# A change to a kernel

A Trainium2 kernel in Tile for eight cores. Each change is traced through the code before it is run; then its result is given, and at the end why.

## The inputs

From the reference program:

~~~python
kernel_name = 'mk_prb_d2_jaxref_r8_2960ca'
~~~

The reference program's inputs, by name, type and shape, before any split over the cores:

~~~text
L0_attn_hidden_states: bfloat16 [8, 256, 512]
L0_attn_qkv_w: bfloat16 [12288, 512]
L0_attn_out_w: bfloat16 [512, 4096]
L0_attn_gate_w: bfloat16 [4096, 512]
L0_attn_norm_w: bfloat16 [4096]
L0_ffn_router_w: bfloat16 [512, 16]
L0_ffn_router_b: bfloat16 [16]
L0_ffn_router_bias: bfloat16 [16]
L0_ffn_ew1: bfloat16 [16, 512, 128]
L0_ffn_eb1: bfloat16 [16, 128]
L0_ffn_ew2: bfloat16 [16, 512, 128]
L0_ffn_eb2: bfloat16 [16, 128]
L0_ffn_ew3: bfloat16 [16, 128, 512]
L0_ffn_eb3: bfloat16 [16, 512]
L0_ffn_sw1: bfloat16 [512, 256]
L0_ffn_sb1: bfloat16 [256]
L0_ffn_sw2: bfloat16 [512, 256]
L0_ffn_sb2: bfloat16 [256]
L0_ffn_sw3: bfloat16 [256, 512]
L0_ffn_sb3: bfloat16 [512]
L1_attn_Wqkv: bfloat16 [512, 384]
L1_attn_bqkv: bfloat16 [384]
L1_attn_Wo: bfloat16 [128, 512]
L1_attn_bo: bfloat16 [512]
L1_ffn_A: bfloat16 [64, 16, 512]
L1_ffn_B: bfloat16 [64, 512, 16]
L1_ffn_Wr: bfloat16 [64, 512]
~~~

## The kernel

This version passes the check below. Parts that the changes do not touch are left out, as marked.

~~~python
import numpy as np
import ml_dtypes
import concourse.bass as bass
from concourse import mybir
from concourse.masks import make_identity
from concourse.libnrt import PhysicalAddress, get_dma_mask_from_physical, logical_to_physical_core_id
BF = mybir.dt.bfloat16
F32 = mybir.dt.float32
AF = mybir.ActivationFunctionType
ALU = mybir.AluOpType
AX = mybir.AxisListType
RG = [list(range(8))]
ALL = ("core_a", "core_b", "hbm")
NE = 16
def input_shard_spec():
    return {
        "L0_attn_hidden_states": (ALL, None, None),
        "L0_attn_qkv_w": (ALL, None),
        "L0_attn_out_w": (None, ALL),
        "L0_attn_gate_w": (ALL, None),
        "L0_attn_norm_w": (ALL,),
    }
def _decay_table():
    heads, block_layers = 32, 32
    base = 1.0 / 2.0 ** (8.0 / heads)
    factor = 1.0 - 1 / (block_layers - 1 + 1e-05) + 1e-05
    slope = base ** (np.arange(heads, dtype=np.float64) + 1.0) * factor
    j = np.arange(128)[:, None]
    i = np.arange(128)[None, :]
    d0 = np.where(i >= j, np.exp(-slope[:, None, None] * np.maximum(i - j, 0)), 0.0)
    d1 = np.exp(-slope[:, None, None] * (128 + i - j))
    t = np.stack([d0, d1], axis=1)
    t = t.reshape(8, 4, 2, 128, 128).transpose(0, 3, 1, 2, 4)
    return np.ascontiguousarray(t).astype(ml_dtypes.bfloat16)
def _slot_table():
    t = np.zeros((16, 33), np.float32)
    t[:, 0:16] = np.arange(16)[:, None] < np.arange(16)[None, :]
    t[:, 16:32] = np.arange(16)[None, :]
    t[:, 32] = np.arange(16)
    return t.astype(ml_dtypes.bfloat16)
def kernel(tc, ins, outs):
    nc = tc.nc
    V, S, G, T, SY = nc.vector, nc.scalar, nc.gpsimd, nc.tensor, nc.sync
    x = ins["L0_attn_hidden_states"]
    out = outs[0]
    stab_d = nc.inline_tensor(_slot_table(), name="slot_tab")
    decay = nc.inline_tensor(_decay_table(), name="decay_tab")
    from contextlib import ExitStack
    with ExitStack() as es:
        P = lambda name, bufs=1: es.enter_context(tc.sbuf_pool(name=name, bufs=bufs))
        cst = P("cst")
        sb = P("sb")
        wk = P("wk", 2)
        wexp = P("wexp", 3)
        ps = es.enter_context(tc.psum_pool(name="ps", bufs=3))
        def pj():
            return ps.tile([128, 512], F32, name="pj", tag="pj", bufs=3)
        def pjT():
            return ps.tile([128, 1024], BF, name="pjT", tag="pj", bufs=3)
        xo = sb.tile([128, 2, 512], BF, name="xo")
        wnat = sb.tile([128, 12, 512], BF, name="wnat", tag="u16")
# ... lines 62 to 70 stand in the diff
        ones1 = cst.tile([128, 1], BF, name="ones1")
        V.memset(ones1[:], 1.0)
        onesb = cst.tile([16, 16], BF, name="onesb")
        V.memset(onesb[:], 1.0)
        mhalf = cst.tile([128, 1], F32, name="mhalf")
        V.memset(mhalf[:], -0.5)
        er = [sb.tile([128, 8 * 514], BF, name=f"er{t}") for t in range(2)]
        kv1 = sb.tile([128, 4, 4, 512], BF, name="kv1")
        rcv0 = sb.tile([128, 8, 514], BF, name="rcv0")
        every = [er[t][:, 0:4096].rearrange("p (r k i) -> p r k i", r=8, k=4) for t in range(2)]
        rcv = [rcv0[:], er[0][:].rearrange("p (r f) -> p r f", r=8)]
        allo = [kv1[:, 2 * t:2 * t + 2].rearrange("p a b d -> p (a b) d") for t in range(2)]
        cc = es.enter_context(tc.collective(replica_groups=RG, shared_outs=[er[0][:], er[1][:], rcv0[:], kv1[:]], sems=7))
        def layernorm(src, dst):
            st = wk.tile([128, 6], F32, name="lnst", tag="lnst")
            V.bn_stats(st[:], src)
            mv, rs = ln_tail(st[:])
            V.tensor_scalar(dst, src, mv[:, 0:1], rs[:], op0=ALU.subtract, op1=ALU.mult)
        def ln_tail(st):
            mv = wk.tile([128, 2], F32, name="lnmv", tag="lnmv")
            rs = wk.tile([128, 1], F32, name="lnrs", tag="lnrs")
            V.bn_aggr(mv[:], st)
            V.tensor_scalar(mv[:, 1:2], mv[:, 1:2], 1e-5, None, op0=ALU.add)
            G.tensor_tensor(rs[:], mv[:, 1:2], mhalf[:], op=ALU.pow)
            return mv, rs
# ... lines 96 to 102 stand in the diff
                T.transpose(pt[:, k * 128:(k + 1) * 128], xn[t][:, k::4], ident[:])
            V.tensor_copy(xnT[:, t].rearrange("p k i -> p (k i)"), pt[:, 0:512])
# ... lines 105 to 112 stand in the diff
        mask = sb.tile([128, 4, 2, 128], BF, name="mask")
        pid = nc.sync.partition_id()
        V.tensor_copy(mask[0:1, 0, 0, 0:1], xnT[0:1, 0, 0, 0:1])
        SY.dma_start(out=mask[:], in_=decay[bass.ds(pid, 1)].rearrange("o j h k i -> (o j) h k i"))
# ... lines 117 to 122 stand in the diff
        SY.dma_start(out=rbb[:, 0, :], in_=ins["L0_ffn_router_b"].rearrange("(o e) -> o e", o=1).broadcast_to([128, 16]))
        SY.dma_start(out=rbb[:, 1, :], in_=ins["L0_ffn_router_bias"].rearrange("(o e) -> o e", o=1).broadcast_to([128, 16]))
        rows = sb.tile([16, 128], BF, name="rows")
        V.memset(rows[:], 0.0)
        SY.dma_start(out=rows[0:4, :], in_=ins["L0_attn_norm_w"].rearrange("(a b) -> a b", b=128))
        SY.dma_start(out=rows[4:6, :], in_=ins["L0_ffn_sb1"].rearrange("(a b) -> a b", b=128))
        SY.dma_start(out=rows[6:8, :], in_=ins["L0_ffn_sb2"].rearrange("(a b) -> a b", b=128))
        SY.dma_start(out=rows[8:11, :], in_=ins["L1_attn_bqkv"].rearrange("(a b) -> a b", b=128))
        stab = sb.tile([16, 33], BF, name="stab")
        SY.dma_start(out=stab[:], in_=stab_d[:, :])
        eb12 = sb.tile([16, 2, 128], BF, name="eb12")
        SY.dma_start(out=eb12[:, 0, :], in_=ins["L0_ffn_eb1"][:, :])
        SY.dma_start(out=eb12[:, 1, :], in_=ins["L0_ffn_eb2"][:, :])
        sw12 = sb.tile([128, 2, 4, 256], BF, name="sw12", tag="sw12")
        SY.dma_start(out=sw12[:, 0], in_=ins["L0_ffn_sw1"].rearrange("(p k) e -> p k e", k=4))
        SY.dma_start(out=sw12[:, 1], in_=ins["L0_ffn_sw2"].rearrange("(p k) e -> p k e", k=4))
        sw3 = sb.tile([128, 2, 512], BF, name="sw3")
        SY.dma_start(out=sw3[:], in_=ins["L0_ffn_sw3"].rearrange("(c p) e -> p c e", p=128))
        eb3 = sb.tile([16, 512], BF, name="eb3")
        SY.dma_start(out=eb3[:], in_=ins["L0_ffn_eb3"][:, :])
# ... lines 143 to 150 stand in the diff
        wo = sb.tile([128, 4, 512], BF, name="wo")
        cols = cst.tile([128, 16], F32, name="cols")
        nws = cst.tile([128, 4], F32, name="nws")
        eng = [0]
        def evac(o, i):
            eng[0] ^= 1
            if eng[0]:
                S.copy(o, i)
# ... lines 159 to 171 stand in the diff
                    for k in range(4):
# ... lines 173 to 178 stand in the diff
                for c in range(2):
                    for k in range(4):
                        T.transpose(pt[:, (c * 4 + k) * 128:(c * 4 + k + 1) * 128], gnat[:, hh * 2 + c, k::4], ident[:])
                evac(wg[:, 2 * hh:2 * hh + 2].rearrange("p a k o -> p (a k o)"), pt[:])
                yield
            pt = pjT()
            T.transpose(pt[:, 0:16], rows[:], ident[0:16, 0:16])
            V.tensor_copy(cols[:], pt[:, 0:16])
            V.tensor_scalar(nws[:], cols[:, 0:4], 0.5, None, op0=ALU.mult)
            for h in range(4):
                pt = pjT()
                for m in range(4):
                    T.transpose(pt[:, m * 128:(m + 1) * 128], onat[:, m, h * 128:(h + 1) * 128], ident[:])
                V.tensor_scalar(wo[:, h, :], pt[:, 0:512], nws[:, h:h + 1], None, op0=ALU.mult)
                yield
        kT = [[sb.tile([128, 4, 512], BF, name=f"kT{c}")[:] for c in range(2)], [kv1[:, c] for c in range(2)]]
        vt = [[sb.tile([128, 4, 512], BF, name=f"vt{c}")[:] for c in range(2)], [kv1[:, 2 + c] for c in range(2)]]
        snd = [None, None]
        def proj_steps(p, c, st):
            rhs = [every[p][:, 4 * c:4 * c + 4, k, :] for k in range(4)]
# ... lines 199 to 228 stand in the diff
                for jc in range(p + 1):
                    psc = ps.tile([128, 512], F32, name="sc", tag="sc", bufs=2)
                    for b in range(4):
                        T.matmul(psc[:, b * 128:(b + 1) * 128], lhsT=kT[jc][c][:, h, b * 128:(b + 1) * 128],
                                 rhs=qT[:, h, b * 128:(b + 1) * 128], start=True, stop=True)
                    sm_t = wk.tile([128, 4, 128], BF, name="smt", tag=f"smt{jc}", bufs=2)
                    mk = mask[:, h, p - jc, :].rearrange("p (o i) -> p o i", o=1).broadcast_to([128, 4, 128])
# ... lines 236 to 241 stand in the diff
                        T.matmul(pat[:, b * 128:(b + 1) * 128], lhsT=vt[jc][c][:, b, h * 128:(h + 1) * 128],
                                 rhs=sms[jc][:, b, :], start=(jc == 0), stop=(jc == p))
                V.scalar_tensor_tensor(gd_t[:, h, :], gs[:, h, :], 1.0, pat[:], op0=ALU.add, op1=ALU.mult)
                sq = wk.tile([128, 512], BF, name="sq", tag="sq")
                S.activation(sq[:], pat[:], AF.Square)
                yield
                for b in range(4):
                    T.matmul(pss[:, b * 4 + h:b * 4 + h + 1], lhsT=sq[:, b * 128:(b + 1) * 128], rhs=ones1[:],
                             start=True, stop=True)
            sst = wk.tile([128, 4, 1], F32, name="sst", tag="sst")
            V.tensor_reduce(sst[:].rearrange("p b o -> p (b o)"), pss[:, 0:16].rearrange("p (b h) -> p b h", h=4),
                            axis=AX.X, op=ALU.add)
            hi = snd[p][:, 4 * c:4 * c + 4, 512:513]
# ... lines 255 to 264 stand in the diff
            cc.wait_inc(cc.sems[2 + p], inc, acquire=[rcv0[:] if p == 0 else er[0][:]])
        def weave(*gens):
            live = list(gens)
            while live:
                for g in list(live):
                    for _ in range(g[1]):
                        try:
                            next(g[0])
                        except StopIteration:
                            live.remove(g)
                            break
        def chain(*gens):
            for g in gens:
                yield from g
        gT = sb.tile([16, 2, 128], BF, name="gT")
        selb = sb.tile([16, 16], BF, name="selb")
        idi = sb.tile([1, 17], mybir.dt.int32, name="idi")
        bsl = sb.tile([128, 32], F32, name="bsl")
        def router_steps():
            for t in range(2):
                pr = pj()
                for k in range(4):
                    T.matmul(pr[:, 0:16], lhsT=xnT[:, t, k, :], rhs=rwt[:, k, :], start=(k == 0), stop=(k == 3))
                yield
                lg = wk.tile([128, 16], F32, name="lg", tag="lg")
                V.tensor_tensor(lg[:], pr[:, 0:16], rbb[:, 0, :], op=ALU.add)
                mx = wk.tile([128, 1], F32, name="mx", tag="mx")
                V.tensor_reduce(mx[:], lg[:], axis=AX.X, op=ALU.max, negate=True)
                ex = wk.tile([128, 16], F32, name="ex", tag="ex")
                sm = wk.tile([128, 1], F32, name="sm", tag="sm")
                S.activation(ex[:], lg[:], AF.Exp, bias=mx[:], accum_out=sm[:])
                rsm = wk.tile([128, 1], F32, name="rsm", tag="rsm")
                V.reciprocal(rsm[:], sm[:])
                sc = wk.tile([128, 16], F32, name="scr", tag="scr")
                V.scalar_tensor_tensor(sc[:], ex[:], rsm[:], rbb[:, 1, :], op0=ALU.mult, op1=ALU.add)
                gm = wk.tile([128, 8], F32, name="gm", tag="gm")
                V.memset(gm[:, 4:8], -3e38)
                V.tensor_reduce(gm[:, 0:4], sc[:].rearrange("p (g e) -> p g e", g=4), axis=AX.X, op=ALU.max)
                g8 = wk.tile([128, 8], F32, name="g8", tag="g8")
                V.max(g8[:], gm[:])
                pen = wk.tile([128, 4], F32, name="pen", tag="pen")
                V.tensor_scalar(pen[:], gm[:, 0:4], g8[:, 1:2], -3e38, op0=ALU.is_lt, op1=ALU.mult)
                sel = wk.tile([128, 16], F32, name="sel", tag="sel")
                V.tensor_tensor(sel[:].rearrange("p (g e) -> p g e", g=4), sc[:].rearrange("p (g e) -> p g e", g=4),
                                pen[:].rearrange("p (g o) -> p g o", o=1).broadcast_to([128, 4, 4]), op=ALU.add)
                s8 = wk.tile([128, 8], F32, name="s8", tag="s8")
                V.max(s8[:], sel[:])
                gt = wk.tile([128, 16], BF, name="gt", tag="gt")
                V.scalar_tensor_tensor(gt[:], sel[:], s8[:, 1:2], sc[:], op0=ALU.is_ge, op1=ALU.mult)
                yield
                pt = pjT()
                T.transpose(pt[0:16, 0:128], gt[:], ident[:])
                V.tensor_copy(gT[:, t, :], pt[0:16, 0:128])
            gTf = gT[:].rearrange("e t i -> e (t i)")
            nz = wk.tile([16, 256], BF, name="nz", tag="nz", bufs=1)
            cnt = wk.tile([16, 1], F32, name="cnt", tag="cnt", bufs=1)
            V.tensor_scalar(nz[:], gTf, 0.0, None, op0=ALU.not_equal, op1=ALU.add, accum_out=cnt[:])
            flag = wk.tile([16, 1], BF, name="flag", tag="flag", bufs=1)
            V.tensor_scalar(flag[:], cnt[:], 0.5, None, op0=ALU.is_gt)
            yield
            pm = pj()
            T.matmul(pm[0:16, 0:1], lhsT=stab[:, 0:16], rhs=flag[:], start=True, stop=True)
            T.matmul(pm[0:16, 1:2], lhsT=onesb[:], rhs=flag[:], start=True, stop=True)
            pms = wk.tile([16, 2], F32, name="pms", tag="pms", bufs=1)
            V.tensor_copy(pms[:], pm[0:16, 0:2])
            dd = wk.tile([16, 3], F32, name="dd", tag="dd", bufs=1)
            V.scalar_tensor_tensor(dd[:, 0:1], pms[:, 0:1], -2.0, pms[:, 1:2], op0=ALU.mult, op1=ALU.add)
            V.tensor_tensor(dd[:, 1:2], dd[:, 0:1], stab[:, 32:33], op=ALU.add)
            V.scalar_tensor_tensor(dd[:, 2:3], flag[:], 0.5, dd[:, 1:2], op0=ALU.is_lt, op1=ALU.mult)
            pos = wk.tile([16, 1], F32, name="pos", tag="pos", bufs=1)
            V.tensor_tensor(pos[:], dd[:, 2:3], pms[:, 0:1], op=ALU.add)
            V.tensor_scalar(selb[:], stab[:, 16:32], pos[:], None, op0=ALU.is_equal)
            yield
            pm = pj()
# ... lines 339 to 341 left out
            yield
            pm = pj()
# ... lines 344 to 346 left out
        base = [sb.tile([128, 512], F32, name=f"base{t}") for t in range(2)]
        for t in range(2):
            G.tensor_tensor(base[t][:], xo[:, t, :], brow[:, 0, :], op=ALU.add)
# ... lines 350 to 352 left out
        why = "slot order is a permutation of 0..15"
        def up(i, s, L, b1, b2):
            ph = pj()
            for w in range(2):
                for k in range(4):
                    T.matmul(ph[:, w * 256:(w + 1) * 256], lhsT=L(w, k), rhs=xnT[:, :, k, :], start=(k == 0), stop=(k == 3))
            s1 = wk.tile([128, 256], BF, name="s1", tag="s1", bufs=2)
            S.activation(s1[:], ph[:, 0:256], AF.Silu, bias=b1)
            if s is not None:
                pg = ps.tile([128, 512], F32, name="sc", tag="sc", bufs=2)
                T.matmul(pg[:, 0:256], lhsT=selb[:, s:s + 1].broadcast_to([16, 128]), rhs=gT[:].rearrange("e t i -> e (t i)"),
                         start=True, stop=True)
                s1g = wk.tile([128, 256], BF, name="s1g", tag="s1g", bufs=2)
                V.tensor_tensor(s1g[:], s1[:], pg[:, 0:256], op=ALU.mult)
            else:
                s1g = s1
            V.scalar_tensor_tensor(hga[:, i, :], ph[:, 256:512], b2, s1g[:], op0=ALU.add, op1=ALU.mult)
        def routed_up(i, s):
# ... lines 371 to 373 left out
            SY.dma_start(out=w12[:, 0], in_=ins["L0_ffn_ew1"][bass.ds(e, 1)].rearrange("o (p k) i -> (o p) k i", k=4))
            SY.dma_start(out=w12[:, 1], in_=ins["L0_ffn_ew2"][bass.ds(e, 1)].rearrange("o (p k) i -> (o p) k i", k=4))
            SY.dma_start(out=w3a[:, i, :], in_=ins["L0_ffn_ew3"][bass.ds(e, 1)].rearrange("o p i -> (o p) i"))
            up(i, s, lambda w, k: w12[:, w, k, :], bsl[:, s:s + 1], bsl[:, 16 + s:17 + s])
        def more(lo, hi):
            for s in range(lo, hi):
                routed_up(s - lo, s)
            for t in range(2):
                py = pj()
                for i in range(hi - lo):
                    T.matmul(py[:], lhsT=hga[:, i, t * 128:(t + 1) * 128], rhs=w3a[:, i, :], start=(i == 0), stop=(i == hi - lo - 1))
                V.tensor_tensor(base[t][:], py[:], base[t][:], op=ALU.add)
        def shared_steps():
            for c in range(2):
                up(NS + c, None, lambda w, k: sw12[:, w, k, c * 128:(c + 1) * 128], cols[:, 4 + c:5 + c], cols[:, 6 + c:7 + c])
                yield
        def expert_steps():
            for s in range(NS):
                routed_up(s, s)
                yield
            for t in range(2):
                py = pj()
                for c in range(2):
                    T.matmul(py[:], lhsT=hga[:, NS + c, t * 128:(t + 1) * 128], rhs=sw3[:, c, :], start=(c == 0), stop=False)
                T.matmul(py[:], lhsT=gT[:, t, :], rhs=eb3[:], start=False, stop=False)
                for s in range(NS):
                    T.matmul(py[:], lhsT=hga[:, s, t * 128:(t + 1) * 128], rhs=w3a[:, s, :], start=False, stop=(s == NS - 1))
                V.tensor_tensor(base[t][:], py[:], base[t][:], op=ALU.add)
                yield
        def rare_experts():
            nact = nc.values_load(idi[0:1, 16:17], min_val=0, max_val=16, skip_runtime_bounds_check_because="a count of 16 flags")
            with tc.If(nact > NS):
                more(NS, NS + 2)
                with tc.If(nact > NS + 2):
                    more(NS + 2, NS + 6)
                    more(NS + 6, NE)
        L1 = {}
        def l1_weights():
            w1o = sb.tile([128, 2048], BF, name="w1o", tag="sw12")
            L1["wq"] = w1o[:, 0:1536].rearrange("p (k e) -> p k e", k=4)
            L1["wo"] = w1o[:, 1536:2048]
            SY.dma_start(out=L1["wq"], in_=ins["L1_attn_Wqkv"].rearrange("(k p) e -> p k e", k=4))
            SY.dma_start(out=L1["wo"], in_=ins["L1_attn_Wo"][:, :])
            wrn = sb.tile([64, 512], BF, name="wrn", tag="xn0")
            SY.dma_start(out=wrn[:], in_=ins["L1_ffn_Wr"][:, :])
            an = []
            for rb, tg in enumerate(("gnat", "onat")):
                a = sb.tile([128, 4, 512], BF, name=f"anat{rb}", tag=tg)
                for z in range(2):
                    SY.dma_start(out=a[z * 64:(z + 1) * 64], in_=ins["L1_ffn_A"][:, z * 8 + rb * 4:z * 8 + rb * 4 + 4, :])
                an.append(a)
            bsb = sb.tile([128, 8192], BF, name="bsb", tag="u16")
            bn = ins["L1_ffn_B"].rearrange("k d r -> k (d r)")
            SY.dma_start(out=bsb[0:64, :], in_=bn)
            SY.dma_start(out=bsb[64:128, 0:8184], in_=bn[:, 8:8192])
            L1["bv"] = bsb[:].rearrange("p (d r) -> p d r", r=16)
            aT = sb.tile([128, 4, 8, 128], BF, name="aT")
            L1["aT"] = aT
            for rb in range(2):
                for kk in range(2):
                    pt = pjT()
                    for j in range(2):
                        for r in range(4):
                            T.transpose(pt[:, (j * 4 + r) * 128:(j * 4 + r + 1) * 128], an[rb][:, r, (kk * 2 + j) * 128:(kk * 2 + j + 1) * 128], ident[:])
                    for j in range(2):
                        evac(aT[:, kk * 2 + j, rb * 4:rb * 4 + 4].rearrange("p r o -> p (r o)"), pt[:, j * 512:(j + 1) * 512])
                    yield
            wrT = sb.tile([128, 4, 64], BF, name="wrT")
            L1["wr"] = wrT
            pt = pjT()
            for k in range(4):
                T.transpose(pt[:, k * 64:(k + 1) * 64], wrn[:, k * 128:(k + 1) * 128], ident[0:64, 0:64])
            evac(wrT[:].rearrange("p k o -> p (k o)"), pt[:, 0:256])
# ... lines 447 to 453 stand in the diff
            pas = []
            for z in range(2):
                pa = pj()
                for r in range(8):
                    T.matmul(pa[:, 0:256], lhsT=ident[:], rhs=rcv[t][:, r, z * 256:(z + 1) * 256],
                             start=(r == 0), stop=(r == 7))
                pas.append(pa)
            ss = wk.tile([128, 1], F32, name="ss", tag="ss")
            V.tensor_reduce(ss[:], rcv[t][:, :, 512:514], axis=AX.XY, op=ALU.add)
            rr = wk.tile([128, 1], F32, name="rr", tag="rr")
            V.tensor_scalar(ss[:], ss[:], 1.0 / 4096, 1e-5, op0=ALU.mult, op1=ALU.add)
            G.tensor_tensor(rr[:], ss[:], mhalf[:], op=ALU.pow)
            yield
            st = wk.tile([128, 2, 6], F32, name="lnst2", tag="lnst2")
            for z in range(2):
                bz = base[t][:, z * 256:(z + 1) * 256]
                V.scalar_tensor_tensor(bz, pas[z][:, 0:256], rr[:], bz, op0=ALU.mult, op1=ALU.add)
                V.bn_stats(st[:, z, :], bz)
            xn1 = wk.tile([128, 512], BF, name="xn1", tag="xn1")
            mv, rs = ln_tail(st[:])
            xT = wk.tile([128, 4, 128], BF, name="xT", tag="xT")
            xT1[t] = xT
            for z in range(2):
                V.tensor_scalar(xn1[:, z * 256:(z + 1) * 256], base[t][:, z * 256:(z + 1) * 256], mv[:, 0:1], rs[:],
                                op0=ALU.subtract, op1=ALU.mult)
            G.tensor_tensor(base[t][:], base[t][:], brow[:, 1, :], op=ALU.add)
            yield
            for z in range(2):
                pt = pjT()
                for k in range(2):
                    kk = 2 * z + k
                    T.transpose(pt[:, k * 128:(k + 1) * 128], xn1[:, kk * 128:(kk + 1) * 128], ident[:])
                (S.copy if z == 0 else V.tensor_copy)(xT[:, 2 * z:2 * z + 2].rearrange("p k i -> p (k i)"), pt[:, 0:256])
            yield
        def l1_router(t):
            xT = xT1[t]
            pr = ps.tile([128, 512], F32, name="op", tag="op", bufs=2)
            for k in range(4):
                T.matmul(pr[:, 0:64], lhsT=xT[:, k, :], rhs=L1["wr"][:, k, :], start=(k == 0), stop=(k == 3))
            scs = wk.tile([128, 64], F32, name="scs", tag="scs")
            V.tensor_copy(scs[:], pr[:, 0:64])
            m1 = wk.tile([128, 8], F32, name="m1", tag="m1")
            m2 = wk.tile([128, 8], F32, name="m2", tag="m2")
            tmp = wk.tile([128, 64], F32, name="tmp64", tag="tmp64")
            V.max(m1[:], scs[:])
            nm = wk.tile([128, 1], F32, name="nm", tag="nm")
            V.tensor_scalar(nm[:], m1[:, 0:1], -1.0, None, op0=ALU.mult)
            ee = wk.tile([128, 64], F32, name="ee", tag="ee")
            S.activation(ee[:], scs[:], AF.Exp, bias=nm[:])
            V.match_replace(tmp[:], m1[:], scs[:], -3e38)
            V.max(m2[:], tmp[:])
            yield
            em = wk.tile([128, 64], F32, name="em", tag="em")
            sg = wk.tile([128, 1], F32, name="sg", tag="sg")
            V.scalar_tensor_tensor(em[:], scs[:], m2[:, 7:8], ee[:], op0=ALU.is_ge, op1=ALU.mult, accum_out=sg[:])
            rg = wk.tile([128, 1], F32, name="rg", tag="rg")
            V.reciprocal(rg[:], sg[:])
            g2 = wk.tile([128, 2, 64], BF, name="g2", tag="g2")
# ... lines 512 to 518 stand in the diff
            V.tensor_copy(gTT[:], ptg[:, 0:128])
            yield
# ... lines 521 to 595 stand in the diff
                masks = [get_dma_mask_from_physical(q, phys[0]) for q in phys]
                pa = PhysicalAddress.from_phys(phys[0], node_id=arm.node_id_4)
                cc.remote_dma(allo[t][:, me, lo:hi], obf[t][:, lo:hi], remote_sem=sem, pid=pa.pnc, routing_id=arm.pa.rid,
                              dma_engine_mask=masks[me])
                if me == 0:
                    cc.wait_inc(sem, sum(bin(m).count("1") for m in masks), acquire=[allo[t][:, :, lo:hi]])
            SY.dma_start(out=oap[t][:, :, lo:hi], in_=allo[t][:, :, lo:hi])
        def opt(name):
            return ps.tile([128, 512], F32, name="op", tag="op", bufs=2)
# ... lines 605 to 626 stand in the diff
                    exchange(0)
# ... lines 628 to 654 stand in the diff
        for z in range(2):
            pw = opt("pw1") if z == 0 else ps.tile([128, 512], F32, name="at", tag="at", bufs=1)
            l1_lora_down(1, pw, z * 256, (z + 1) * 256, False)
# ... lines 658 to 662 stand in the diff
~~~

## The check

Each version is built for the chip and then run in the instruction-level simulator with its race detector on. The run must end, and the outputs must be finite and agree with the reference within bounds. A version can fail by a data race, a semaphore race, a deadlock, NaN or inf, wrong values, a read of memory that it has not written, or a refusal by the build. The simulator fills memory that was never written with NaN and refuses most reads of bytes that still belong to an earlier tile. Tile gives a tile its slot at its first write; tiles of one tag take their slots in the order in which the code first writes them, while other ready work may be reordered; a deadlock over slots is found when the kernel is built.

## Change 1, to the kernel above

~~~diff
--- before.py
+++ after.py
@@ -62,9 +62,7 @@
         qw = ins["L0_attn_qkv_w"].rearrange("(m p) d -> p m d", p=128)
         S.preload_act_table(AF.Silu)
         SY.dma_start(out=xo[:, 0, :], in_=x[0, 0:128, :])
-        SY.dma_start(out=wnat[:, 0:4, :], in_=qw[:, 0:4, :])
-        SY.dma_start(out=xo[:, 1, :], in_=x[0, 128:256, :])
-        for m in range(4, 12, 4):
+        for m in range(0, 8, 4):
             SY.dma_start(out=wnat[:, m:m + 4, :], in_=qw[:, m:m + 4, :])
         ident = cst.tile([128, 128], BF, name="ident")
         make_identity(nc, ident[:])
@@ -96,7 +94,7 @@
         xn = [sb.tile([128, 512], BF, name=f"xn{t}", tag=f"xn{t}") for t in range(2)]
         xnT = sb.tile([128, 2, 4, 128], BF, name="xnT")
         incs = []
-        for t in range(2):
+        def gather_half(t):
             layernorm(xo[:, t, :], xn[t][:])
             pt = pjT()
             for k in range(4):
@@ -105,8 +103,10 @@
             incs.append(cc.remote_dma_broadcast_einops(
                 every[t].rearrange("p r k i -> p r (k i)"), xnT[:, t].rearrange("p k i -> p (k i)"),
                 remote_sem=cc.sems[t], repeat="R P F -> S P R F"))
-        for t in range(2):
-            cc.wait_inc(cc.sems[t], incs[t], acquire=[er[t][:]])
+        gather_half(0)
+        cc.wait_inc(cc.sems[0], incs[0], acquire=[er[0][:]])
+        V.tensor_copy(wnat[0:1, 8, 0:1], xnT[0:1, 0, 0, 0:1])
+        SY.dma_start(out=wnat[:, 8:12, :], in_=qw[:, 8:12, :])
         gnat = sb.tile([128, 4, 512], BF, name="gnat", tag="gnat")
         V.tensor_copy(gnat[0:1, 0, 0:1], xnT[0:1, 0, 0, 0:1])
         SY.dma_start(out=gnat[:], in_=ins["L0_attn_gate_w"].rearrange("(m p) d -> p m d", p=128))
@@ -117,6 +117,8 @@
         onat = sb.tile([128, 4, 512], BF, name="onat", tag="onat")
         V.tensor_copy(onat[0:1, 0, 0:1], xnT[0:1, 0, 0, 0:1])
         SY.dma_start(out=onat[:], in_=ins["L0_attn_out_w"].rearrange("(m p) d -> p m d", p=128))
+        V.tensor_copy(xo[0:1, 1, 0:1], xnT[0:1, 0, 0, 0:1])
+        SY.dma_start(out=xo[:, 1, :], in_=x[0, 128:256, :])
         rwt = sb.tile([128, 4, 16], BF, name="rwt")
         SY.dma_start(out=rwt[:], in_=ins["L0_ffn_router_w"].rearrange("(p k) e -> p k e", k=4))
         rbb = sb.tile([128, 2, 16], BF, name="rbb")
@@ -143,8 +145,6 @@
         brow = sb.tile([128, 2, 512], BF, name="brow")
         SY.dma_start(out=brow[:, 0, :], in_=ins["L0_ffn_sb3"].rearrange("(o e) -> o e", o=1).broadcast_to([128, 512]))
         SY.dma_start(out=brow[:, 1, :], in_=ins["L1_attn_bo"].rearrange("(o e) -> o e", o=1).broadcast_to([128, 512]))
-        bvb = sb.tile([128, 128], BF, name="bvb")
-        SY.dma_start(out=bvb[:], in_=ins["L1_attn_bqkv"].rearrange("(o e) -> o e", o=1)[:, 256:384].broadcast_to([128, 128]))
         wqk = sb.tile([128, 8, 4, 128], BF, name="wqk")
         wv = sb.tile([128, 4, 4, 128], BF, name="wv")
         wg = sb.tile([128, 4, 4, 128], BF, name="wg")
@@ -159,13 +159,14 @@
             else:
                 V.tensor_copy(o, i)
         def qkv_weights():
-            for h in range(4):
-                pt = pjT()
-                for c in range(2):
-                    for k in range(4):
-                        T.transpose(pt[:, (c * 4 + k) * 128:(c * 4 + k + 1) * 128], wnat[:, 3 * h + c, k::4], ident[:])
-                evac(wqk[:, 2 * h:2 * h + 2].rearrange("p a k o -> p (a k o)"), pt[:])
             for hh in range(2):
+                for h in (2 * hh, 2 * hh + 1):
+                    pt = pjT()
+                    for c in range(2):
+                        for k in range(4):
+                            T.transpose(pt[:, (c * 4 + k) * 128:(c * 4 + k + 1) * 128], wnat[:, 3 * h + c, k::4], ident[:])
+                    evac(wqk[:, 2 * h:2 * h + 2].rearrange("p a k o -> p (a k o)"), pt[:])
+                    yield
                 pt = pjT()
                 for c in range(2):
                     h = hh * 2 + c
@@ -173,6 +174,7 @@
                         T.transpose(pt[:, (c * 4 + k) * 128:(c * 4 + k + 1) * 128], wnat[:, 3 * h + 2, k::4], ident[:])
                 for c in range(2):
                     evac(wv[:, :, hh * 2 + c, :], pt[:].rearrange("p (c k o) -> p c k o", c=2, k=4)[:, c])
+                yield
         def other_weights():
             for hh in range(2):
                 pt = pjT()
@@ -199,30 +201,37 @@
             qT = wk.tile([128, 4, 512], BF, name="qT", tag="qT")
             gs = wk.tile([128, 4, 512], BF, name="gs", tag="gs")
             st["q"], st["g"] = qT, gs
-            for b in range(4):
+            def vstep(b):
                 pv = pj()
                 for k in range(4):
                     T.matmul(pv[:], lhsT=every[p][:, 4 * c + b, k, :], rhs=wv[:, k].rearrange("p h o -> p (h o)"),
                              start=(k == 0), stop=(k == 3))
                 S.activation(vt[p][c][:, b, :], pv[:], AF.Silu)
-                yield
-            for h in range(4):
-                for w in range(2):
-                    pq = pj()
-                    for k in range(4):
-                        T.matmul(pq[:], lhsT=wqk[:, 2 * h + w, k, :], rhs=rhs[k], start=(k == 0), stop=(k == 3))
-                    S.activation((qT if w == 0 else kT[p][c])[:, h, :], pq[:], AF.Silu)
-                    yield
+            def qstep(h, w):
+                pq = pj()
+                for k in range(4):
+                    T.matmul(pq[:], lhsT=wqk[:, 2 * h + w, k, :], rhs=rhs[k], start=(k == 0), stop=(k == 3))
+                S.activation((qT if w == 0 else kT[p][c])[:, h, :], pq[:], AF.Silu)
+            def gstep(h):
                 pg = pj()
                 for k in range(4):
                     T.matmul(pg[:], lhsT=wg[:, h, k, :], rhs=rhs[k], start=(k == 0), stop=(k == 3))
                 S.activation(gs[:, h, :], pg[:], AF.Tanh, scale=0.5)
+            vs = [(vstep, b) for b in range(4)]
+            hs = [[(qstep, h, 0), (qstep, h, 1), (gstep, h)] for h in range(4)]
+            if (p, c) == (0, 0):
+                order = hs[0][:2] + hs[1][:2] + vs + [hs[0][2], hs[1][2]] + hs[2] + hs[3]
+            else:
+                order = vs + hs[0] + hs[1] + hs[2] + hs[3]
+            for f, *a in order:
+                f(*a)
                 yield
         def att_steps(p, c, st):
             if c == 0:
                 snd[p] = sb.tile([128, 8, 514], BF, name=f"snd{p}", tag="snd")
             qT, gs = st["q"], st["g"]
             gd_t = wk.tile([128, 4, 512], BF, name="gated", tag="gated", bufs=1)
+            last, pos = (p, c) == (1, 1), []
             pss = ps.tile([128, 512], F32, name="op", tag="op", bufs=2)
             for h in range(4):
                 sms = []
@@ -236,6 +245,12 @@
                     V.tensor_tensor(sm_t[:], psc[:].rearrange("p (b i) -> p b i", b=4), mk, op=ALU.mult)
                     sms.append(sm_t)
                 yield
+                if last and h == 3:
+                    for b in range(4):
+                        po = ps.tile([128, 512], F32, name="op", tag="op", bufs=2) if b == 0 else pj()
+                        for hh in range(3):
+                            T.matmul(po[:], lhsT=gd_t[:, hh, b * 128:(b + 1) * 128], rhs=wo[:, hh, :], start=(hh == 0), stop=False)
+                        pos.append(po)
                 pat = ps.tile([128, 512], F32, name="at", tag="at", bufs=1)
                 for b in range(4):
                     for jc in range(p + 1):
@@ -255,10 +270,10 @@
             V.tensor_copy(hi, sst[:])
             V.tensor_tensor(snd[p][:, 4 * c:4 * c + 4, 513:514], sst[:], hi, op=ALU.subtract)
             for b in range(4):
-                po = ps.tile([128, 512], F32, name="op", tag="op", bufs=2)
-                for h in range(4):
+                po = pos[b] if last else ps.tile([128, 512], F32, name="op", tag="op", bufs=2)
+                for h in range(3 if last else 0, 4):
                     T.matmul(po[:], lhsT=gd_t[:, h, b * 128:(b + 1) * 128], rhs=wo[:, h, :], start=(h == 0), stop=(h == 3))
-                S.copy(snd[p][:, 4 * c + b, 0:512], po[:])
+                (V.tensor_copy if last and b % 2 else S.copy)(snd[p][:, 4 * c + b, 0:512], po[:])
                 yield
         def exchange(p):
             inc = cc.remote_dma_broadcast_einops(rcv[p], snd[p][:], remote_sem=cc.sems[2 + p], rearrange="R P S F -> S P R F")
@@ -447,7 +462,10 @@
             yield
         q1 = sb.tile([128, 256], BF, name="q1")
         k1 = sb.tile([128, 256], BF, name="k1")
-        v1 = sb.tile([128, 2, 128], BF, name="v1")
+        vp = sb.tile([128, 2, 512], BF, name="vp")
+        qb = cst.tile([128, 1], F32, name="qb")
+        scl = 1.0 / np.sqrt(128.0)
+        V.tensor_scalar(qb[:], cols[:, 8:9], float(scl), None, op0=ALU.mult)
         xT1 = [None, None]
         gTT1 = [None, None]
         def l1_front(t):
@@ -512,7 +530,7 @@
             V.tensor_scalar(g2[:], em[:].rearrange("p (o e) -> p o e", o=1).broadcast_to([128, 2, 64]), rg[:], 2.0,
                             op0=ALU.mult, op1=ALU.mult)
             yield
-            ptg = pjT()
+            ptg = ps.tile([128, 1024], BF, name="atT", tag="at", bufs=1)
             T.transpose(ptg[:, 0:128], g2[:].rearrange("p a b -> p (a b)"), ident[:])
             gTT = wk.tile([128, 128], BF, name="gTT", tag="gTT")
             gTT1[t] = gTT
@@ -521,75 +539,77 @@
         def l1_qkv(t):
             xT = xT1[t]
             wq1 = L1["wq"]
+            def proj(ps_, w):
+                for k in range(4):
+                    T.matmul(ps_, lhsT=wq1[:, k, w * 128:(w + 1) * 128], rhs=xT[:, k, :], start=(k == 0), stop=(k == 3))
+            pk = ps.tile([128, 512], F32, name="sc", tag="sc", bufs=2)
+            proj(pk[:, 0:128], 1)
+            S.activation(k1[:, t * 128:(t + 1) * 128], pk[:, 0:128], AF.Identity, bias=cols[:, 9:10])
+            yield
             pq = ps.tile([128, 512], F32, name="sc", tag="sc", bufs=2)
-            def qk(w):
-                for k in range(4):
-                    T.matmul(pq[:, w * 128:(w + 1) * 128], lhsT=wq1[:, k, w * 128:(w + 1) * 128], rhs=xT[:, k, :],
-                             start=(k == 0), stop=(k == 3))
-            qk(1)
-            qk(0)
-            for k in range(4):
-                T.matmul(pq[:, 256:384], lhsT=xT[:, k, :], rhs=wq1[:, k, 256:384], start=(k == 0), stop=(k == 3))
-            S.activation(k1[:, t * 128:(t + 1) * 128], pq[:, 128:256], AF.Identity, bias=cols[:, 9:10])
-            S.activation(q1[:, t * 128:(t + 1) * 128], pq[:, 0:128], AF.Identity, bias=cols[:, 8:9])
-            V.tensor_tensor(v1[:, t, :], pq[:, 256:384], bvb[:], op=ALU.add)
-            yield
-        ph1 = [None, None]
+            proj(pq[:, 0:128], 2)
+            proj(pq[:, 128:256], 0)
+            vT = wk.tile([128, 128], BF, name="vT", tag="vT")
+            S.activation(vT[:], pq[:, 0:128], AF.Identity, bias=cols[:, 10:11])
+            S.activation(q1[:, t * 128:(t + 1) * 128], pq[:, 128:256], AF.Identity, bias=qb[:], scale=float(scl))
+            yield
+            pv = ps.tile([128, 512], F32, name="op", tag="op", bufs=2)
+            T.matmul(pv[:], lhsT=vT[:], rhs=L1["wo"], start=True, stop=True)
+            S.copy(vp[:, t, :], pv[:])
+            yield
         hg1 = [None, None]
         def l1_lora_up(t):
-            phs = []
+            hg = wk.tile([128, 8, 128], BF, name="hg", tag="hg", bufs=1)
+            hg1[t] = hg
             for rb in range(2):
                 ph = pj()
                 for r in range(4):
                     for k in range(4):
                         T.matmul(ph[:, r * 128:(r + 1) * 128], lhsT=L1["aT"][:, k, rb * 4 + r, :], rhs=xT1[t][:, k, :],
                                  start=(k == 0), stop=(k == 3))
-                phs.append(ph)
-                yield
-            ph1[t] = phs
+                S.copy(hg[:, rb * 4:rb * 4 + 4, :].rearrange("p r i -> p (r i)"), ph[:])
+                yield
         def l1_lora_gate(t):
-            hg = wk.tile([128, 8, 128], BF, name="hg", tag="hg", bufs=1)
-            hg1[t] = hg
             for rb in range(2):
-                V.tensor_tensor(hg[:, rb * 4:rb * 4 + 4, :], ph1[t][rb][:].rearrange("p (r i) -> p r i", r=4),
-                                gTT1[t][:].rearrange("p (o i) -> p o i", o=1).broadcast_to([128, 4, 128]), op=ALU.mult)
+                hz = hg1[t][:, rb * 4:rb * 4 + 4, :]
+                V.tensor_tensor(hz, hz, gTT1[t][:].rearrange("p (o i) -> p o i", o=1).broadcast_to([128, 4, 128]), op=ALU.mult)
                 yield
         def l1_lora_down(t, pf, lo, hi, last):
             for r in range(8):
                 T.matmul(pf[:, 0:hi - lo], lhsT=hg1[t][:, r, :], rhs=L1["bv"][:, lo:hi, r], start=(r == 0), stop=(last and r == 7))
-        scl = 1.0 / np.sqrt(128.0)
+        rs1 = [None, None]
         def l1_att(t):
             pS = ps.tile([128, 512], F32, name="sc", tag="sc", bufs=2)
             T.matmul(pS[:, 0:256], lhsT=q1[:, t * 128:(t + 1) * 128], rhs=k1[:], start=True, stop=True)
-            mx = wk.tile([128, 1], F32, name="mx1", tag="mx1")
-            V.tensor_reduce(mx[:], pS[:, 0:256], axis=AX.X, op=ALU.max)
             nm = wk.tile([128, 1], F32, name="nm1", tag="nm1")
-            V.tensor_scalar(nm[:], mx[:], -scl, None, op0=ALU.mult)
+            V.tensor_reduce(nm[:], pS[:, 0:256], axis=AX.X, op=ALU.max, negate=True)
             pe = wk.tile([128, 256], BF, name="pe", tag="pe")
             sm = wk.tile([128, 1], F32, name="sm1", tag="sm1")
-            S.activation(pe[:], pS[:, 0:256], AF.Exp, bias=nm[:], scale=float(scl), accum_out=sm[:])
+            S.activation(pe[:], pS[:, 0:256], AF.Exp, bias=nm[:], accum_out=sm[:])
             yield
             rs = wk.tile([128, 1], F32, name="rs1", tag="rs1")
+            rs1[t] = rs
             V.reciprocal(rs[:], sm[:])
-            V.tensor_scalar(pe[:], pe[:], rs[:], None, op0=ALU.mult)
+            if t == 1:
+                V.tensor_scalar(pe[:], pe[:], rs[:], None, op0=ALU.mult)
             pt = pjT()
             for j in range(2):
                 T.transpose(pt[:, j * 128:(j + 1) * 128], pe[:, j * 128:(j + 1) * 128], ident[:])
             pT = wk.tile([128, 2, 128], BF, name="pT", tag="pT")
+            pT1[t] = pT
             V.tensor_copy(pT[:].rearrange("p j i -> p (j i)"), pt[:, 0:256])
             yield
-            po = ps.tile([128, 512], F32, name="at", tag="at", bufs=1)
+        pT1 = [None, None]
+        oap = out.rearrange("b (t p) d -> t p b d", t=2)
+        def l1_pv(t, pw, lo, hi, first):
             for j in range(2):
-                T.matmul(po[:, 0:128], lhsT=v1[:, j, :], rhs=pT[:, j, :], start=(j == 0), stop=(j == 1))
-            oT = wk.tile([128, 128], BF, name="oT", tag="oT")
-            oT1[t] = oT
-            V.tensor_copy(oT[:], po[:, 0:128])
-            yield
-        oT1 = [None, None]
-        oap = out.rearrange("b (t p) d -> t p b d", t=2)
+                T.matmul(pw[:, 0:hi - lo], lhsT=pT1[t][:, j, :], rhs=vp[:, j, lo:hi], start=(first and j == 0), stop=(j == 1))
         obf = [sb.tile([128, 512], BF, name=f"obf{t}") for t in range(2)]
         def finish(t, pw, lo, hi, sem):
-            V.tensor_tensor(obf[t][:, lo:hi], pw[:, 0:hi - lo], base[t][:, lo:hi], op=ALU.add)
+            if t == 0:
+                V.scalar_tensor_tensor(obf[t][:, lo:hi], pw[:, 0:hi - lo], rs1[t][:], base[t][:, lo:hi], op0=ALU.mult, op1=ALU.add)
+            else:
+                V.tensor_tensor(obf[t][:, lo:hi], pw[:, 0:hi - lo], base[t][:, lo:hi], op=ALU.add)
             for arm in tc.SwitchCoreId([mybir.EngineType.Pool]):
                 me = arm.logical % 8
                 phys = [logical_to_physical_core_id(arm.logical - me + r, arm.node_id_4) for r in range(8)]
@@ -605,22 +625,25 @@
         sts = {(p, c): {} for p in range(2) for c in range(2)}
         pr_ = lambda p, c: proj_steps(p, c, sts[p, c])
         at_ = lambda p, c: att_steps(p, c, sts[p, c])
-        qkv_weights()
         chunks = [(0, 0), (0, 1), (1, 0), (1, 1)]
-        ow = other_weights()
-        sides = [ow, chain(router_steps(), shared_steps()), chain(expert_steps()),
+        qw_, ow = qkv_weights(), other_weights()
+        for _ in range(2):
+            next(qw_)
+        sides = [chain(qw_, ow), chain(router_steps(), shared_steps()), chain(expert_steps()),
                  chain(l1_weights(), l1_front(0), l1_qkv(0))]
         prev = None
         for n, (p, c) in enumerate(chunks):
             pg, side = pr_(p, c), sides[n]
             if n == 3:
                 rare_experts()
-            for i in range(7):
-                if n > 0 or i > 3:
-                    next(side, None)
+            for i in range(10 if n == 0 else 7):
                 next(pg)
+                next(side, None)
                 if prev is not None:
                     next(prev, None)
+            if n == 0:
+                gather_half(1)
+                cc.wait_inc(cc.sems[1], incs[1], acquire=[er[1][:]])
             if prev is not None:
                 weave((prev, 1))
                 if n == 2:
@@ -628,27 +651,28 @@
             prev = at_(p, c)
             for h in range(3):
                 for _ in range(3):
-                    next(pg)
+                    if next(pg, 0) == 0:
+                        break
                     next(side, None)
                 next(prev)
                 next(prev)
             weave((pg, 1))
             if n < 3:
                 weave((side, 1))
+        weave((sides[3], 1))
         S.preload_act_table(AF.Exp)
-        weave((prev, 2), (chain(sides[3], l1_router(0)), 1))
+        weave((prev, 1))
         exchange(1)
-        weave((l1_lora_up(0), 1))
+        weave((l1_router(0), 1), (l1_lora_up(0), 1))
         weave((l1_lora_gate(0), 1))
         weave((l1_front(1), 1))
         pf0 = opt("pf0")
         l1_lora_down(0, pf0, 0, 512, True)
         V.tensor_tensor(base[0][:], pf0[:], base[0][:], op=ALU.add)
-        weave((chain(l1_router(1)), 1), (chain(l1_qkv(1), l1_att(0)), 1))
+        weave((l1_router(1), 1), (chain(l1_qkv(1), l1_att(0)), 2), (l1_lora_up(1), 1))
         pw0 = opt("pw0")
-        T.matmul(pw0[:], lhsT=oT1[0][:], rhs=L1["wo"], start=True, stop=True)
+        l1_pv(0, pw0, 0, 512, True)
         finish(0, pw0, 0, 512, cc.sems[4])
-        weave((l1_lora_up(1), 1))
         weave((l1_lora_gate(1), 1))
         weave((l1_att(1), 1))
         pw1 = []
@@ -658,5 +682,5 @@
             pw1.append(pw)
         for z in range(2):
             lo, hi = z * 256, (z + 1) * 256
-            T.matmul(pw1[z][:, 0:256], lhsT=oT1[1][:], rhs=L1["wo"][:, lo:hi], start=False, stop=True)
+            l1_pv(1, pw1[z], lo, hi, False)
             finish(1, pw1[z], lo, hi, cc.sems[5 + z])
~~~

### Trace

1. The diff in order.
   - Loads: `wnat` rows 0:8 load at once; rows 8:12 and `xo[:, 1, :]` load later, each behind a one-element Vector copy from `xnT`.
   - The gather loop becomes `gather_half(t)`. Half 0 runs at once and half 1 inside chunk 0, with `cc.sems[0]`, `cc.sems[1]` and `er[0]`, `er[1]`.
   - `bvb` goes.
   - `qkv_weights` becomes a generator.
   - `proj_steps` is reordered for chunk (0, 0).
   - `att_steps` for (1, 1) opens four `po` groups early, on tags `op` and `pj`.
   - `v1` becomes `vp`. New `qb` is computed from `cols[:, 8:9]`.
   - `ptg` moves to tag `at`. `l1_qkv`, the LoRA steps, `l1_att`, `l1_pv` and `finish` are rewritten around `vp` and `rs1`.
   - The main loop has a new issue order.

2. Late loads. `V.tensor_copy(wnat[0:1, 8, 0:1], xnT[0:1, 0, 0, 0:1])` reads `xnT` half 0, written by `gather_half(0)`. The DMA then overwrites the same byte range, and Tile orders that write after write. `xo[:, 1, :]` is loaded before `gather_half(1)` reads it in the main loop, and before `G.tensor_tensor(base[t][:], xo[:, t, :], ...)` is traced. Both have a writer first.

3. Order of `qkv_weights`. Trip hh=0 yields after h=0, after h=1, and after the V weights of heads 0 and 1. Two `next(qw_)` calls give `wqk[:, 0:4]`. Chunk (0, 0) then runs the projections of heads 0 and 1 on four steps, each followed by `next(side)`.
   - The third qw step, during projection step 1, writes `wv` for heads 0 and 1. Steps 2 to 4 write heads 2 and 3 of `wqk`, then `wv` for heads 2 and 3.
   - `vstep` runs as step 5 and reads all of `wv`. The side has by then done four steps: hh=0 V, h=2, h=3, hh=1 V. `wv` is complete.
   - Steps 9 and 10 are `gstep` for heads 0 and 1, reading `wg`. Side call 5 finds qw exhausted, passes through `chain` to `ow`, and writes `wg[:, 0:2]`; call 6 writes `wg[:, 2:4]`.

   Each weight is written before its first use.

4. The delayed half 1. After the ten steps of chunk 0, `gather_half(1)` and `cc.wait_inc(cc.sems[1], incs[1], ...)` are issued. `incs` gets index 0 first and index 1 second, so `incs[1]` exists. Readers of `every[1]` are the chunks with p=1, and readers of `xnT[:, 1]` are the router and shared steps of chunk 1. All are traced later. Each semaphore has one sender round and one wait.

5. Remote writes into reused buffers. `rcv[1]` is `er[0]`. Can a peer write it while this core still projects from it? A core issues `exchange(1)` after its wait on `exchange(0)`, whose increments come from peers whose `snd[0]` needed all their p=0 attention, hence their reads of `er[0]`. Delaying half 1 removes none of that chain. `allo` over `kv1` is likewise reached only after `exchange(1)` data, which needs the receiver's own p=1 attention.

6. PSUM slots for (1, 1). Do the early groups starve anyone? Banks: `pj` 3, `sc` 2, `op` 2, `at` 1, eight in all. `pss` holds one `op` bank, `pos[0]` the other, and `pos[1..3]` all three `pj` banks.
   - In chunk 3, `next(prev)` runs six times, stopping after the second yield of h=2.
   - `weave((pg, 1))` and `weave((sides[3], 1))` drain every other `pj` user before `weave((prev, 1))` reaches h=3.
   - Nothing else asks for `pj` until the four evacuations release them.
   - Each group has start at hh=0 and stop at h=3, in its own bank, so no `first_mm` clears another group's bits, which the Trainium skill's page on PSUM ties to bank and quadrant.

   No slot cycle appears.

7. `l1_qkv` and `vp`. `vT` is [128 dims, 128 tokens] with bias `cols[:, 10:11]`, which is row 10 of `rows`, values 256:384 of `L1_attn_bqkv`, the ones `bvb` held. `T.matmul(pv[:], lhsT=vT[:], rhs=L1["wo"])` gives tokens by 512, one bank. The scale moves to q through `bias=qb[:]` and `scale=float(scl)`, so `l1_att` drops it consistently. For t=0, `finish` multiplies by `rs1`; for t=1 `pe` is normalised, because LoRA shares the accumulation. The algebra agrees.

8. Who writes `cols` before `qb` reads it? The new line is `V.tensor_scalar(qb[:], cols[:, 8:9], float(scl), None, op0=ALU.mult)`. It stands at the same indentation as `q1 = sb.tile(...)` and `xT1 = [None, None]`, after the end of `l1_weights`. It is thus kernel body text, traced when the body reaches it, and not inside a generator.
   - `cols = cst.tile([128, 16], F32, name="cols")` only names the tile.
   - The printed writer is `V.tensor_copy(cols[:], pt[:, 0:16])`, inside `other_weights`, which contains `yield`.
   - The generator is created at `qw_, ow = qkv_weights(), other_weights()`, below all these definitions, and its body first runs inside chunk 0 at side call 5.

   The read of `cols[:, 8:9]` is therefore traced before any write of `cols`.

9. Could scheduling cure step 8? Tile tracks dependencies in traced order. A later write after an earlier read is a write-after-read, so the copy into `cols` is held behind the `qb` read rather than in front of it. No writer precedes it, and the tile has no slot from a first write at that point. Other uses, such as `nws`, `bias=cols[:, 9:10]` and `cols[:, 4 + c:5 + c]`, sit inside `ow` after the copy or inside generators that run after `ow`, so only the `qb` line is exposed. Its value would also feed `q1` as a bias, carrying NaN onward; the read itself comes first.

10. Remaining places.
    - `hg` has one buffer: `l1_lora_down(0, ...)` is traced before `l1_lora_up(1)` writes the next one.
    - `gTT1[t]` is set before each `l1_lora_gate`.
    - `pw1[1]` on tag `at` follows `ptg` of t=1, consumed by `V.tensor_copy(gTT[:], ...)`.
    - `l1_pv` with `first=False` starts nothing, after a LoRA start at r=0.
    - The new PSUM operands go only to Vector, Scalar and Tensor engines.

11. Weighing. Loads, weight order, slots, remote ordering and the new algebra close. The `qb` line does not: it consumes column 8 of `cols` before the only printed write, on every schedule. NaN in an output would be a consequence of that read, so the forecast is a read of unwritten memory.

Verdict before the run: it reads memory that it has not written, or goes out of bounds (chance of passing: 4 in 100).

### Result

The version read memory that it had not written, or went out of bounds.

~~~text
concourse.bass_interp.WorkerFailure: Worker process crashed during simulation: 1 (exit code 1), 2 (exit code 1), 3 (exit code 1), 4 (exit code 1), 5 (exit code 1), 6 (exit code 1), 7 (exit code 1), 8 (exit code 1)
Worker 1 raised RuntimeError: Attempt to read data for sbuf tensor cols_197 (id: 38) accessed memory that's uninitialized
(The other workers' errors are in this exception's `raised`, and on stderr.)
~~~

## Trying a fix

Step 8 of the trace found this fault. The message's `cols_197` is the tile `cols`, and the uninitialized read is the body-level `qb` line on column 8. A repair has to trace it after `V.tensor_copy(cols[:], pt[:, 0:16])`; beside `nws` that writer always precedes it.

~~~diff
--- before.py
+++ after.py
@@ -188,4 +188,5 @@
             V.tensor_copy(cols[:], pt[:, 0:16])
             V.tensor_scalar(nws[:], cols[:, 0:4], 0.5, None, op0=ALU.mult)
+            V.tensor_scalar(qb[:], cols[:, 8:9], float(scl), None, op0=ALU.mult)
             for h in range(4):
                 pt = pjT()
@@ -466,5 +467,4 @@
         qb = cst.tile([128, 1], F32, name="qb")
         scl = 1.0 / np.sqrt(128.0)
-        V.tensor_scalar(qb[:], cols[:, 8:9], float(scl), None, op0=ALU.mult)
         xT1 = [None, None]
         gTT1 = [None, None]
~~~

The read of column 8 now follows the write of `cols` in traced order, and chunk 0 drains `other_weights` before `l1_qkv(0)` reads `qb`. `qb` and `scl` are bound before that generator first runs, and no space is added. The remaining risk is a second fault hidden by this early stop, in the PSUM order or the remote writes; the eight banks and the exchange chain recount cleanly. Chance of passing: 84 in 100.

The patched version passed the check.

The run confirms that computing `qb` after the copy into `cols` removes the unwritten read, and no second fault appeared in the simulator; the patched version was not run on a chip. The patch cures the fault. Both hunks serve one move and were tested together. It gives up no part of the change and adds no ordering beyond the dependence of `qb` on `cols`. The line could also stand elsewhere, as long as it is traced after that copy and before `l1_qkv(0)` reads `qb`.

## Why change 1 failed

The deciding rule comes from the code and from how Tile orders work. A generator's body emits nothing until it is advanced, and Tile orders accesses as they are traced. A fill that `other_weights()` emits at the seventh `next(side, None)` of chunk 0 cannot serve a read in the kernel body above. Before the change, columns 8 and 9 of `cols` were read only in `l1_qkv`, which runs after chunk 0 has drained that generator.

A chip would be expected to give wrong values (not run): `qb` would take whatever bytes lay there and bias every row of `q1`, and nothing recomputes it.

The trace in hindsight. Step 8 decided it, by finding that `cols` is written only inside a generator that runs later; step 9 correctly adds that Tile cannot reorder the copy in front.

Step 5 is false in "after its wait on `exchange(0)`": `cc.wait_inc` by default executes nothing and holds no engine. What exists is that the matmuls of `l1_front(0)` on `rcv[0]`, traced before the last attention steps of (1, 1), wait for that count. Step 4's list of readers of `xnT[:, 1]` is incomplete: the routed experts read it too, through `up`, but they are traced later still, so its conclusion stands.

The failing version got as far as running in the simulator, so the build accepted it. The pass of the patched version, which keeps the rest of change 1, supports the conclusions of steps 2 to 7 and 10 in the simulator only. The unprinted lines played no part, as the message confirms the missing writer.

To carry over. When a change adds or moves a line that reads a tile filled inside a generator, find the `next` call that emits the fill and check that it is traced before the new read.
